# A change to a kernel

A Trainium2 kernel in raw Bass. Each change is traced through the code before it is run; then its result is given, and at the end why.

## The inputs

From the reference program:

~~~python
kernel_name = 'mk_lm_tower_d1_tok_ids1024_r4_bd6b4f'
~~~

The reference program's inputs, by name, type and shape:

~~~text
x: int32 [64, 128]
L0_tok_tw0: float32 [64, 256]
L0_tok_tw1: float32 [448, 256]
L0_tok_tw2: float32 [3584, 256]
L0_tok_tw3: float32 [46161, 256]
L0_tok_ts0: float32 [1, 256]
L0_tok_ts1: float32 [1, 256]
L0_tok_ts2: float32 [1, 256]
L0_tok_ts3: float32 [1, 256]
L0_attn_norm1_w: float32 [256]
L0_attn_in_proj_w: float32 [1064, 256]
L0_attn_conv_w: float32 [544, 1, 4]
L0_attn_conv_b: float32 [544]
L0_attn_A_param: float32 [8, 16]
L0_attn_dt_bias: float32 [8]
L0_attn_D_skip: float32 [8]
L0_attn_out_proj_w: float32 [256, 512]
L0_attn_out_proj_b: float32 [256]
L0_attn_norm2_w: float32 [256]
L0_attn_fc1_w: float32 [1024, 256]
L0_attn_fc1_b: float32 [1024]
L0_attn_fc2_w: float32 [256, 1024]
L0_attn_fc2_b: float32 [256]
L0_ffn_weight_int8: int8 [256, 256]
L0_ffn_weight_scale: float32 [256, 1]
L0_ffn_bias: float32 [256]
~~~

## The kernel

This version passes the check below. Parts that the changes do not touch are left out, as marked.

~~~python
from contextlib import ExitStack
import concourse.bass as bass
from concourse import mybir
from concourse.alu_op_type import AluOpType as ALU
ACT = mybir.ActivationFunctionType
AX = mybir.AxisListType
F32 = mybir.dt.float32
BF16 = mybir.dt.bfloat16
I32 = mybir.dt.int32
I8 = mybir.dt.int8
P = 128
SEQS, LEN, D = 64, 128, 256
KD = D // P
G = 4
GROUPS = SEQS // G
TOK = G * LEN
# ... lines 17 to 21 left out
TAPS = 4
# ... lines 23 to 39 left out
MAGIC = 12582912.0
# ... lines 41 to 48 left out
        self.sem, self.per = sem, per
    def at(self, g, k=None):
        return g * self.per + (self.per if k is None else k)
def build(nc, a, out):
    with ExitStack() as ctx:
        def sb(name, shape, dt=F32):
            return ctx.enter_context(nc.sbuf_tensor(name, shape, dt))
        def sem(name):
            return ctx.enter_context(nc.semaphore(name))
        def signal(name, per):
            return Signal(sem(name), per)
# ... lines 60 to 64 left out
        w_q = sb("w_q", [P, KD, D], BF16)
        ident = sb("ident", [P, P])
        ident_b = sb("ident_b", [P, P], BF16)
# ... lines 68 to 78 left out
        mu3 = sb("mu3", [P, SEQS])
# ... lines 80 to 87 left out
        def cn(name, rows=slice(0, P)):
            s, n = where[name]
            return cols[rows, s:s + n]
        bank = [ctx.enter_context(nc.psum_tensor(f"bank{i}", [P, 512], F32)) for i in range(8)]
# ... lines 92 to 112 left out
        def dve_scale_pair(dve, n):
            dve.wait_ge(gathered[2 * n // GATHERS], 16 * GATHERS)
            dve.wait_ge(ts_row, n + 1)
            dve.tensor_tensor(h[:, 2 * n * D:(2 * n + 2) * D], pair_bank[n % len(pair_bank)][:, :],
                              h[:, 2 * n * D:(2 * n + 2) * D], ALU.mult).then_inc(ts_used, 1)
        LATE_WEIGHTS = ((w_fc1, "w_fc1"), (w_out, "w_out"), (w_fc2, "w_fc2"), (fc2_b, "fc2_b"), (out_b, "out_b"))
        def rows(g, j=0, n=1):
            return h[:, bass.ds((g * G + j) * D, n * D)]
        with ExitStack() as part:
            def tmp(name, shape, dt=F32):
                return part.enter_context(nc.sbuf_tensor(name, shape, dt))
# ... lines 124 to 159 left out
            def _(sp):
                sp.dma_start(ids[:], a["ids_t"]).then_inc(ids_in, 16)
                sp.dma_start(ts4[:], a["ts"]).then_inc(const_in, 16)
                sp.dma_start(tsb[:], a["ts_rows"]).then_inc(const_in, 16)
                sp.dma_start(cols[:], a["cols"]).then_inc(const_in, 16)
                sp.dma_start(ident[:], a["ident"]).then_inc(const_in, 16)
                for n, (src, np_, nr, _) in enumerate(tiles):
                    if n >= RING:
                        sp.wait_ge(tile_read, n - RING + 1)
                    sp.dma_start(ring[n % RING][0:np_, 0:nr, :], src).then_inc(rows_in[n % RING], 16)
                for dst, name in LATE:
                    sp.dma_start(dst[:], a[name]).then_inc(w_late, 16)
            @block.gpsimd
            def _(pool):
# ... lines 174 to 182 left out
            def _(act):
# ... lines 184 to 194 left out
                for q in range(QUADS):
# ... lines 196 to 199 left out
                    act.activation(hot4[:, q % 2, :], bank[2 + q % 2][0:4, :], ACT.Copy).then_inc(hot_rows, 1)
# ... lines 201 to 209 left out
            def _(pe):
# ... lines 211 to 234 left out
                pe.transpose(bank[2][0:4, 0:P], tmax[:], ident[:]).then_inc(maxT, 1)
                pe.wait_ge(max_step, 3)
                pe.wait_ge(ones_made, 1)
                pe.matmul(bank[3][:, 0:4], ones[0:4, :], diag[:], start=True, stop=True).then_inc(maxT, 1)
            @block.vector
            def _(dve):
# ... lines 241 to 250 left out
                dve.tensor_scalar(hot[:, :, 0], ge[:, 1, :], -1.0, 1.0, ALU.mult, ALU.add).then_inc(hot_made, 1)
                for i in (1, 2):
                    dve.tensor_tensor(hot[:, :, i], ge[:, i, :], ge[:, i + 1, :], ALU.subtract).then_inc(hot_made, 1)
                dve.tensor_copy(hot[:, :, 3], ge[:, 3, :]).then_inc(hot_made, 1)
                dve.tensor_scalar(tok[:, 2, :], ge[:, 1, :], MAGIC, None, ALU.mult).then_inc(hot_made, 1)
# ... lines 256 to 260 left out
                dve.tensor_tensor(small[:, 2:4], small[:, 2:4], small[:, 0:2], ALU.add).then_inc(newton, 1)
# ... lines 262 to 272 left out
                def fold_rows(np_, tier, t, r0, nr):
                    acc = peak[0:np_, tier - 1, 0:nr, :]
# ... lines 275 to 312 left out
                dve.tensor_reduce(tmaxr[:, 0:1], bank[2][0:4, 0:P], AX.X, ALU.max).then_inc(max_step, 1)
                dve.wait_ge(max_step, 2)
                dve.tensor_scalar(diag[:], ident[0:4, 0:4], tmaxr[:, 0:1], None, ALU.mult).then_inc(max_step, 1)
                n = 4
                dve.wait_ge(maxT, 2)
                dve.tensor_scalar(small[:, 4:8], bank[3][:, 0:4], 1e-8, None, ALU.max).then_inc(tok_step, 1)
# ... lines 319 to 333 left out
        def sb(name, shape, dt=F32):
            return stage.enter_context(nc.sbuf_tensor(name, shape, dt))
# ... lines 336 to 368 left out
        half = sb("half", [P, G])
# ... lines 370 to 453 left out
        def dve_split_bias(dve):
            whole, rest, b3 = out_b, utok[:, 1, 0:D], bias3
# ... lines 456 to 460 left out
            dve.tensor_copy(b3[:], whole[:]).then_inc(halved, 1)
            dve.wait_ge(halved, 1)
            dve.tensor_tensor(rest[64:P], whole[64:P], b3[64:P], ALU.subtract).then_inc(halved, 1)
# ... lines 464 to 466 left out
            dve.tensor_tensor(rest[96:P], rest[96:P], b3[96:P], ALU.subtract).then_inc(halved, 1)
            dve.wait_ge(halved, 4)
            dve.tensor_copy(b3[96:P], rest[96:P]).then_inc(halved, 1)
        def pe_out_bias(pe, dst):
            pe.matmul(dst[:, :].rearrange("p (j c) -> p j c", j=2), pick[:],
                      bias3[:].unsqueeze(1).to_broadcast([P, 2, D]), start=True, stop=False,
                      skip_group_check=True)
        def dve_quantise(dve, g):
            tk = lambda i, j: tok[:, i, bass.ds(g * G + j, 1)]
            for j in range(G):
                dve.tensor_scalar(rows(g, j), rows(g, j), tk(0, j), tk(2, j), ALU.mult, ALU.add).then_inc(quant.sem, 1)
# ... lines 478 to 481 left out
        def dve_row_stats(dve, g):
# ... lines 483 to 491 left out
            dve.tensor_scalar(lnst[:, 0, :], mv[:, :, 1], 1e-5, None, ALU.add).then_inc(bn.sem, 1)
            dve.tensor_scalar(lnst[:, 3, :], mv[:, :, 1], 1.0 + 1e-6, 1e-11, ALU.mult, ALU.add).then_inc(bn.sem, 1)
            dve.tensor_scalar(lnst[:, 1, :], mv[:, :, 0], -1.0, None, ALU.mult).then_inc(bn.sem, 1)
        def pool_norm_factors(pool, g):
# ... lines 496 to 498 left out
            pool.tensor_tensor(lnst[:, 2, :], lnst[:, 0, :], half[:, 0:G], ALU.pow).then_inc(ln.sem, 1)
            pool.tensor_tensor(lnst[:, 6, :], lnst[:, 3, :], half[:, 0:G], ALU.pow).then_inc(ln.sem, 1)
            pool.wait_ge(ln.sem, ln.at(g, 2))
            pool.tensor_tensor(lnst[:, 7, :], lnst[:, 6, :], lnst[:, 1, :], ALU.mult).then_inc(ln.sem, 1)
            pool.tensor_copy(rs1[:, bass.ds(g * G, G)], lnst[:, 2, :]).then_inc(ln.sem, 1)
            pool.tensor_tensor(off1[:, bass.ds(g * G, G)], lnst[:, 1, :], lnst[:, 2, :], ALU.mult).then_inc(ln.sem, 1)
        def act_norm_rows(act, g):
# ... lines 506 to 510 left out
            for j in range(G):
                act.activation(xr[:, j, :], rows(g, j), ACT.Identity, bias=lnst[:, 7, j:j + 1],
                               scale=lnst[:, 6, j:j + 1]).then_inc(xr_ready.sem, 1)
# ... lines 514 to 524 left out
        def act_rows_T(act, g):
            for k in range(KD):
# ... lines 527 to 531 left out
                act.activation(xT[:, k, :], tb[k][:, :], ACT.Copy).then_inc(xT_ready.sem, 1)
# ... lines 533 to 547 left out
        def act_small_in(act, g):
# ... lines 549 to 554 left out
            act.activation(dt[:], dt_raw, ACT.Identity, bias=c("dt_bias")).then_inc(dt_in.sem, 1)
            act.activation(soft[:], dt_raw, ACT.Abs, bias=c("dt_bias")).then_inc(dt_in.sem, 1)
        def act_small_dt(act, g):
            act.preload_act_table_set("natural_log_exp_and_others")
            act.wait_ge(dt_in.sem, dt_in.at(g))
            act.activation(soft[:], soft[:], ACT.Exp, scale=-1.0).then_inc(dt_act.sem, 1)
            act.wait_ge(dt_act.sem, dt_act.at(g, 1))
            act.activation(soft[:], soft[:], ACT.Ln, bias=1.0).then_inc(dt_act.sem, 1)
# ... lines 563 to 567 left out
        def act_small_norm(act, g):
            act.wait_ge(ss_mm.sem, ss_mm.at(g))
            act.activation(bsq[:], tb[1][:, LEN:2 * LEN], ACT.Identity, bias=c("eps6")).then_inc(nrm_act.sem, 1)
        def act_small_rsqrt(act, g):
# ... lines 572 to 574 left out
            act.activation(nrm[:], nrm[:], ACT.Exp, scale=-0.5).then_inc(nrm_act.sem, 1)
        def dve_conv_small(dve, g):
            dve.wait_ge(tap0.sem, tap0.at(g))
            for i in range(1, TAPS):
                if i > 1:
                    dve.wait_ge(cv.sem, cv.at(g, i - 1))
                dve.scalar_tensor_tensor(bc[:, i:], tb[0][:, 0:LEN - i], c("bc_tap", TAPS - 1 - i), bc[:, i:],
                                         ALU.mult, ALU.add).then_inc(cv.sem, 1)
        def pe_ss(pe, g):
            pe.wait_ge(bc_sq.sem, bc_sq.at(g))
            pe.matmul(tb[1][:, LEN:2 * LEN], norm_sum[:], bsq[:], start=True, stop=True).then_inc(ss_mm.sem, 1)
# ... lines 586 to 591 left out
        def dve_bc(dve, g):
# ... lines 593 to 599 left out
            dve.scalar_tensor_tensor(nrm[:], bcd[:], 1.5, nrm[:], ALU.add, ALU.mult).then_inc(nrm_dve.sem, 1)
            dve.wait_ge(nrm_dve.sem, nrm_dve.at(g, 3))
            dve.tensor_tensor(bcd[:], bc[:], nrm[:], ALU.mult).then_inc(bc_ready.sem, 1)
        def sp_replicate(sp, g):
            sp.wait_ge(d_ready.sem, d_ready.at(g))
            if since(g):
                sp.wait_ge(d_in.sem, d_in.at(g - 1))
                sp.wait_ge(x_ready.sem, x_ready.at(g - 1))
            for j in range(G):
                sp.dma_start(d_rows[:, j, :], dd[SMALL * j:SMALL * j + HEADS, :]).then_inc(d_stored.sem, 16)
            sp.wait_ge(d_stored.sem, d_stored.at(g))
# ... lines 611 to 616 left out
            sp.wait_ge(bc_ready.sem, bc_ready.at(g))
            if since(g):
                sp.wait_ge(b_in.sem, b_in.at(g - 1))
                sp.wait_ge(c_in.sem, c_in.at(g - 1))
            for j in range(G):
                sp.dma_start(bc_rows[:, j, :], bcd[SMALL * j:SMALL * (j + 1), :]).then_inc(bc_stored.sem, 16)
            sp.wait_ge(bc_stored.sem, bc_stored.at(g))
            if since(g):
                sp.wait_ge(bk_ready.sem, bk_ready.at(g - 1))
                sp.wait_ge(kq.sem, kq.at(g - 1))
# ... lines 627 to 630 left out
        def act_rep(act, g, hgs):
# ... lines 632 to 636 left out
            for hg in hgs:
                for part, w in ((0, "omega"), (1, "neg_omega")):
                    act.activation(X2[:, :, part, hg * SC:(hg + 1) * SC], chunks(d_rep[:, hg, :]), ACT.Copy,
                                   scale=c(w, hg)).then_inc(x_ready.sem, 1)
# ... lines 641 to 649 left out
        def pool_recurrence(pool, g, steps):
# ... lines 651 to 656 left out
            for t in steps:
# ... lines 658 to 661 left out
                pool.tensor_tensor(Gs[:, t + 1, :, :], Gs[:, t, :, :], stp[:], ALU.add).then_inc(rec.sem, 1)
        def dve_last_steps(dve, g):
            for t in range(POOL_STEPS, CL):
# ... lines 665 to 667 left out
                dve.tensor_tensor(Gs[:, t + 1, :, :], Gs[:, t, :, :], stp[:], ALU.add).then_inc(rec.sem, 1)
        def dve_first_products(dve):
# ... lines 670 to 676 left out
            def spare(i, n):
                return qf[:, i * 512:i * 512 + n * 2 * LANES].rearrange("p (n a l) -> p n a l", a=2, l=LANES)
# ... lines 679 to 681 left out
            dve.tensor_tensor(im[2], X2[:, 0::2, :, :], X2[:, 1::2, :, :], ALU.add).then_inc(pair, 1)
            dve.wait_ge(pair, 1)
            dve.tensor_scalar(re[2], re[2], 1.0, None, ALU.add).then_inc(pair, 1)
            done = 3
            for k in (2, 4):
# ... lines 687 to 695 left out
                dve.tensor_tensor(im[2 * k], im[2 * k], spare(1, n), ALU.add).then_inc(pair, 1)
                dve.wait_ge(pair, done + 4)
                dve.tensor_tensor(re[2 * k], re[2 * k], cross, ALU.subtract).then_inc(pair, 1)
                done += 6
            for t in range(0, CL, 8):
# ... lines 701 to 707 left out
                dve.tensor_tensor(Gs[:, t + 8:t + 9, :, :], spare(0, 1), spare(1, 1), ALU.add).then_inc(pair, 1)
                done += 3
            for k in (4, 2):
# ... lines 711 to 717 left out
                dve.tensor_tensor(Gs[:, k:CL:2 * k, :, :], spare(0, n), spare(1, n), ALU.add).then_inc(pair, 1)
                done += 3
            dve.wait_ge(pair, done)
            dve.tensor_tensor(spare(0, CL // 2), X2[:, 0::2, :, :], Gs[:, 0:CL:2, ::-1, :], ALU.mult).then_inc(pair, 1)
# ... lines 722 to 734 left out
        def dve_keys(dve, g):
# ... lines 736 to 747 left out
            dve.tensor_tensor(rm_end[:], ends[:, 0, :], ends[:, 1, :], ALU.add).then_inc(kq.sem, 1)
# ... lines 749 to 758 left out
            dve.scalar_tensor_tensor(ends[:, 3, :], ends[:, 0, :], c("neg_part0"), ends[:, 3, :],
                                     ALU.mult, ALU.add).then_inc(kq.sem, 1)
# ... lines 761 to 771 left out
            dve.tensor_tensor(t1[:, 0], t1[:, 0], t1[:, 1], ALU.add).then_inc(kq.sem, 1)
# ... lines 773 to 777 left out
            dve.tensor_tensor(rm[:], sq4[:, :, 0, :], sq4[:, :, 1, :], ALU.add).then_inc(kq.sem, 1)
# ... lines 779 to 793 left out
        def act_u_tap0(act, g, tiles=range(UT)):
            for f in tiles:
# ... lines 796 to 798 left out
                act.activation(uT[:, f, :], pj[f][:, :], ACT.Identity, bias=c("u_bias", f),
                               scale=c("u_tap", f * TAPS + TAPS - 1)).then_inc(u_tap0.sem, 1)
        def dve_conv_u(dve, g, tiles):
            n = tiles[0] * (TAPS - 1)
            for i in range(1, TAPS):
                for f in tiles:
                    ps = pj[f][:, :].rearrange("p (s t) -> p s t", s=G)
                    acc = uT[:, f, :].rearrange("p (s t) -> p s t", s=G)
# ... lines 807 to 810 left out
                    dve.scalar_tensor_tensor(acc[:, :, i:], ps[:, :, 0:LEN - i],
                                             c("u_tap", f * TAPS + TAPS - 1 - i), acc[:, :, i:],
                                             ALU.mult, ALU.add).then_inc(u_cv.sem, 1)
# ... lines 814 to 848 left out
        def act_utok(act, g):
# ... lines 850 to 852 left out
            for j in range(G):
                act.wait_ge(u_T.sem, u_T.at(g, j + 1))
                act.activation(utok[:, j, :], tb[j % 2][:, :], ACT.Copy).then_inc(utok_ready.sem, 1)
        def act_layer_norm(act, g):
# ... lines 857 to 860 left out
            for j in range(G):
                act.activation(xl[:, j, :], rows(g, j), ACT.Identity, bias=off1[:, bass.ds(g * G + j, 1)],
                               scale=rs1[:, bass.ds(g * G + j, 1)]).then_inc(xl_ready.sem, 1)
        def dve_out_bias(dve, g):
            dve.wait_ge(xl_ready.sem, xl_ready.at(g))
            dve.tensor_tensor(xl[:], xl[:], out_b[:].unsqueeze(1).to_broadcast([P, G, D]), ALU.add) \
                .then_inc(xl_biased.sem, 1)
        def dve_fc2_bias(dve, g):
            dve.wait_ge(xl_ready.sem, xl_ready.at(g))
            dve.tensor_tensor(rows(g, 0, G).rearrange("p (j c) -> p j c", j=G),
                              rows(g, 0, G).rearrange("p (j c) -> p j c", j=G),
                              fc2_b[:].unsqueeze(1).to_broadcast([P, G, D]), ALU.add).then_inc(biased.sem, 1)
        score_bank = (tb[0], tb[1], pj[2], pj[3])
        def pe_scores(pe, g, hg):
# ... lines 875 to 883 left out
            for j in range(G):
                for ch in range(CH):
                    for hh in range(4):
                        own = slice(32 * hh, 32 * hh + 32)
                        t = j * LEN + ch * CL
# ... lines 889 to 891 left out
        def dve_mask(dve, g, hg, hh):
# ... lines 893 to 898 left out
            dve.tensor_tensor(MT[hh][:], score_bank[hh][:, :].rearrange("p (j t) -> p j t", j=G),
                              causal[:].rearrange("p c t -> p (c t)").unsqueeze(1).to_broadcast([P, G, LEN]),
                              ALU.mult).then_inc(m_ready.sem, 1)
        def pe_scan_out(pe, g, hg, pair):
            pe.wait_ge(m_ready.sem, m_ready.at(g, 4 * hg + (4 if hg and pair else 2 * pair + 2 + hg)))
            for j in range(G):
                for hh in (2 * pair, 2 * pair + 1):
                    head = 4 * hg + hh
                    last = pe.matmul(pj[head // 2][64 * (head % 2):64 * (head % 2) + 64, j * LEN:(j + 1) * LEN],
                                     utok[:, j, head * HP:(head + 1) * HP], MT[hh][:, j, :], start=True, stop=True)
            last.then_inc(y_mm.sem, 1)
        def dve_skip(dve, g, tiles):
            for f in tiles:
                dve.wait_ge(y_mm.sem, y_mm.at(g, f + 1))
                dve.scalar_tensor_tensor(uT[:, f, :], uT[:, f, :], c("d_skip", f), pj[f][:, :], ALU.mult, ALU.add) \
# ... lines 914 to 919 left out
        def pe_out(pe, g, bank, add_bias):
            pe.wait_ge(m_ready.sem, m_ready.at(g))
            if since(g) and bank is sbk:
# ... lines 923 to 925 left out
            for n in range(2):
                if add_bias:
                    pe_out_bias(pe, bank[n])
                for j in (2 * n, 2 * n + 1):
                    for f in range(UT):
                        if j == 0:
                            pe.wait_ge(yg_ready.sem, yg_ready.at(g, f + 1))
                        last = pe.matmul(bank[n][:, (j % 2) * D:(j % 2 + 1) * D], sz[:, f, j * LEN:(j + 1) * LEN],
                                         w_out[:, f, :], start=(f == 0 and not add_bias), stop=(f == UT - 1),
                                         skip_group_check=True)
                last.then_inc(o_mm.sem, 1)
        def dve_x2(dve, g, n, bank, biased_here):
# ... lines 938 to 942 left out
            dve.tensor_tensor(xl[:, 2 * n:2 * n + 2, :], bank[n][:, :].rearrange("p (j c) -> p j c", j=2),
                              xl[:, 2 * n:2 * n + 2, :], ALU.add).then_inc(x2_ready.sem, 1)
        def act_sum_squares(act, g, n):
# ... lines 946 to 948 left out
            for j in (2 * n, 2 * n + 1):
                act.activation(gl[n][:, (j % 2) * D:(j % 2 + 1) * D], xl[:, j, :], ACT.Square, scale=D ** -0.5,
                               accum_out=ssq[:, 0, j:j + 1]).then_inc(ssq_ready.sem, 1)
        def pool_rms(pool, g):
            pool.wait_ge(ssq_ready.sem, ssq_ready.at(g))
            pool.tensor_tensor(ssq[:, 1, :], ssq[:, 0, :], eps6[:], ALU.add).then_inc(rsq.sem, 1)
            pool.wait_ge(rsq.sem, rsq.at(g, 1))
            pool.tensor_tensor(ssq[:, 2, :], ssq[:, 1, :], half[:], ALU.pow).then_inc(rsq.sem, 1)
        def act_rms_rows(act, g, staged):
# ... lines 958 to 961 left out
            for j in range(G):
                act.activation(xr[:, j, :], xl[:, j, :], ACT.Copy, scale=ssq[:, 2, j:j + 1]).then_inc(xm_ready.sem, 1)
        def pe_mlp_T(pe, g):
            pe.wait_ge(xm_ready.sem, xm_ready.at(g))
            for k in range(KD):
                for j in range(G):
                    last = pe.matmul(sbk[k][:, j * LEN:(j + 1) * LEN], xr[:, j, k * P:(k + 1) * P], ident[:],
                                     start=(j == 0), stop=(j == G - 1), is_transpose=True, skip_group_check=True)
                last.then_inc(xm_T.sem, 1)
        def act_mlp_T(act, g):
            for k in range(KD):
                act.wait_ge(xm_T.sem, xm_T.at(g, k + 1))
                act.activation(mT[:, k, :], sbk[k][:, :], ACT.Copy).then_inc(xmT_ready.sem, 1)
        def act_seed(act, g):
            act.wait_ge(xmT_ready.sem, xmT_ready.at(g))
            act.wait_ge(x2_ready.sem, x2_ready.at(g))
            for n in range(2):
                act.activation(sbk[n][:, :].rearrange("p (j c) -> p j c", j=2), xl[:, 2 * n:2 * n + 2, :], ACT.Copy) \
                    .then_inc(seeded.sem, 1)
        def pe_fc1(pe, g, n, scanned):
# ... lines 982 to 988 left out
            for k in range(KD):
                last = pe.matmul(pj[n % 4][:, :], w_fc1[:, k, n * P:(n + 1) * P], mT[:, k, :],
                                 start=(k == 0), stop=(k == KD - 1))
            last.then_inc(f1_mm.sem, 1)
        def act_gelu(act, g, n):
# ... lines 994 to 998 left out
            act.activation(gl[n % LEAD][:], pj[n % 4][:, :], ACT.Gelu_apprx_tanh, bias=c("fc1_bias", n)) \
                .then_inc(gelu.sem, 1)
        def pe_fc2(pe, g, n):
# ... lines 1002 to 1004 left out
            for j in range(G):
                last = pe.matmul(sbk[j // 2][:, (j % 2) * D:(j % 2 + 1) * D], gl[n % LEAD][:, j * LEN:(j + 1) * LEN],
                                 w_fc2[:, n, :], start=False, stop=(n == FT - 1),
                                 skip_group_check=True)
# ... lines 1009 to 1011 left out
        def dve_h2(dve, g):
            dve.wait_ge(biased.sem, biased.at(g))
            for n in range(2):
                dve.wait_ge(f2_mm.sem, f2_mm.at(g, FT + n))
                dve.tensor_tensor(rows(g, 2 * n, 2), sbk[n][:, :], rows(g, 2 * n, 2), ALU.add) \
                    .then_inc(h2_ready.sem, 1)
        def dve_stats3(dve, g, j):
            if j == 0:
                dve.drain()
            dve.bn_stats(st3[:, j, :], rows(g, j)).then_inc(stats3.sem, 1)
        def dve_mean3(dve, g):
# ... lines 1023 to 1026 left out
            dve.tensor_copy(mu3[:, bass.ds(g * G, G)], mv3[:, :, 0]).then_inc(mu3_ready.sem, 1)
        def pool_rstd3(pool, g):
# ... lines 1029 to 1031 left out
            pool.tensor_tensor(lnst[:, 5, :], mv3[:, :, 1], eps5[:], ALU.add).then_inc(ln3.sem, 1)
            pool.wait_ge(ln3.sem, ln3.at(g, 1))
            pool.tensor_tensor(lnst[:, 5, :], lnst[:, 5, :], half[:, 0:G], ALU.pow).then_inc(ln3.sem, 1)
            pool.wait_ge(ln3.sem, ln3.at(g, 2))
            pool.tensor_tensor(back3[:], lnst[:, 5, :], minus[:], ALU.mult).then_inc(ln3.sem, 1)
            pool.tensor_copy(rs3[:, bass.ds(g * G, G)], lnst[:, 5, :])
# ... lines 1038 to 1040 left out
        def act_x3(act, g, staged):
# ... lines 1042 to 1045 left out
            for j in range(G):
                act.activation(tmp3[:, j, :], rows(g, j), ACT.Identity, bias=back3[:, j:j + 1],
                               scale=rs3[:, bass.ds(g * G + j, 1)]).then_inc(x3.sem, 1)
# ... lines 1049 to 1053 left out
        def dve_extremes(dve, g):
            ends3 = rows(g, 0, G).rearrange("p (j c) -> p j c", j=G)
# ... lines 1056 to 1059 left out
            dve.tensor_tensor(mx3[:], mx3[:], mv3[:, :, 0], ALU.subtract).then_inc(extreme, 1)
            dve.tensor_tensor(mn3[:], mv3[:, :, 0], mn3[:], ALU.subtract).then_inc(extreme, 1)
# ... lines 1062 to 1068 left out
        def turns(eng, turn):
# ... lines 1070 to 1073 left out
            with eng.Fori(4, GROUPS - 1) as g:
                turn(g, True, True, True, True, True)
            turn(GROUPS - 1, True, True, True, True, False)
            turn(GROUPS, False, True, True, True, False)
            turn(GROUPS + 1, False, False, True, True, False)
            turn(GROUPS + 2, False, False, False, True, False)
        def pe_warm(pe, dst, n):
            for _ in range(n):
                pe.matmul(dst[:, :], ident[:], w_out[:, 0:2, :].rearrange("p f c -> p (f c)"), start=True, stop=True,
                          skip_group_check=True)
        def pe_turn(pe):
            def turn(g, first, second, third, fourth, nxt):
# ... lines 1086 to 1092 left out
                if third:
                    if not second:
                        pe_warm(pe, pj[0], 5)
# ... lines 1096 to 1100 left out
                for n in range(FT + LEAD):
# ... lines 1102 to 1120 left out
                    if second and first and n == FT + 1:
                        if not third:
                            pe_warm(pe, sbk[0], 12)
                        pe_u_T(pe, p, g if first else None, 2)
                        pe_u_T(pe, p, g if first else None, 3)
                    if second and first and n == FT + 2:
                        pe_scores(pe, p, 0)
                        if not third:
                            pe_warm(pe, sbk[0], 4)
# ... lines 1130 to 1146 left out
                if not third and fourth:
                    pe_warm(pe, pj[0], 8)
            turns(pe, turn)
        def act_turn(act):
            def turn(g, first, second, third, fourth, nxt):
# ... lines 1152 to 1183 left out
                if fourth and third and not second:
                    act_x3(act, g - 3, GROUPS - 1)
# ... lines 1186 to 1215 left out
        def dve_turn(dve):
# ... lines 1217 to 1305 left out
            dve.memset(half[:], -0.5).then_inc(begun, 1)
# ... lines 1307 to 1327 left out
            pool_norm_factors(pool, 0)
            turns(pool, turn)
        with nc.Block() as block:
            @block.sync
            def _(sp):
                def turn(g, first, second, third, fourth, nxt):
                    if first:
                        sp_replicate(sp, g)
                turns(sp, turn)
            @block.tensor
            def _(pe):
                pe.wait_ge(w_late, 16 * len(LATE_WEIGHTS))
                pe_warm(pe, sbk[0], 10)
                pe.wait_ge(w_scaled, KD)
                pe.wait_ge(ts_used, PAIRS)
                pe_turn(pe)
            @block.scalar
            def _(act):
                act.wait_ge(w_late, 16 * len(LATE_WEIGHTS))
                for k in range(KD):
                    act.activation(w_fc1[:, k, :], w_fc1[:, k, :], ACT.Copy, scale=c("norm2", k)).then_inc(w_scaled, 1)
                act_turn(act)
            @block.vector
            def _(dve):
                dve_turn(dve)
            @block.gpsimd
            def _(pool):
                pool.wait_ge(begun, 1)
                pool.wait_ge(w_late, 16 * len(LATE_WEIGHTS))
                pool_turn(pool)
        stage.close()
# ... lines 1359 to 1415 stand in the diff
                pe.wait_ge(gm_max, 1)
# ... lines 1417 to 1521 stand in the diff
                dve.wait_ge(gm_T, 1)
                dve.tensor_reduce(xmax[0:1, 1:2], bank[0][0:1, 0:P], AX.X, ALU.max).then_inc(gm_max, 1)
                dve.wait_ge(gm_T, 2)
                dve.tensor_scalar(xmax[:, 2:3], bank[1][:, 0:1], 1.0 / 127.0, 1e-5, ALU.mult, ALU.max) \
                    .then_inc(xs_step, 1)
                dve.wait_ge(xs_step, 1)
                dve.reciprocal(xmax[:, 3:4], xmax[:, 2:3]).then_inc(xs_step, 1)
                dve.wait_ge(xs_step, 2)
                dve.tensor_scalar(rs_q[:], rs3[:], xmax[:, 3:4], None, ALU.mult).then_inc(xs_step, 1)
                dve.wait_ge(xs_step, 3)
# ... lines 1532 to 1575 stand in the diff
           L0_attn_fc2_w, L0_attn_fc2_b, L0_ffn_weight_int8, L0_ffn_weight_scale, L0_ffn_bias):
    import numpy as np
    import concourse.bacc as bacc
    from concourse.bass_utils import run_bass_kernel_spmd
    x = np.asarray(x)
    f = {n: np.asarray(v) for n, v in locals().items() if n.startswith("L0_")}
    def wide(w):
        return np.ascontiguousarray(w.reshape(-1, P, w.shape[1]).transpose(1, 0, 2))
    def tall(v):
        return v.reshape(-1, P).T
    def rows(v):
        return np.ascontiguousarray(np.broadcast_to(v.reshape(1, -1), (P, v.size)))
    def column(n):
        return np.zeros((P, n), np.float32)
    head, part, n = np.meshgrid(np.arange(4), np.arange(2), np.arange(NST), indexing="ij")
    head, part, n = head.ravel(), part.ravel(), n.ravel()
    A = f["L0_attn_A_param"]
    taps = f["L0_attn_conv_w"][:, 0, :]
    cols = {k: column(w) for k, w in COLUMNS}
    for hg in range(HG):
        cols["a_eff"][:, hg] = A[4 * hg + head, n]
    cols["norm1"][:] = tall(f["L0_attn_norm1_w"])
    cols["norm2"][:] = tall(f["L0_attn_norm2_w"])
    cols["bc_tap"][:] = np.tile(taps[DIN:], (G, 1))
    cols["bc_bias"][:, 0] = np.tile(f["L0_attn_conv_b"][DIN:], G)
    for j in range(G):
        cols["dt_bias"][SMALL * j:SMALL * j + HEADS, 0] = f["L0_attn_dt_bias"]
    cols["u_tap"][:] = taps[:DIN].reshape(UT, P, TAPS).transpose(1, 0, 2).reshape(P, UT * TAPS)
    cols["u_bias"][:] = tall(f["L0_attn_conv_b"][:DIN])
    cols["d_skip"][:] = tall(np.repeat(f["L0_attn_D_skip"], HP))
# ... lines 1606 to 1611 left out
    s, t = np.arange(P)[:, None, None], np.arange(LEN).reshape(1, CH, CL)
    ids = x.astype(np.int32) if x.dtype != np.int32 else x
    ts = np.concatenate([f[f"L0_tok_ts{i}"] for i in range(4)])
    arrays = {
# ... lines 1616 to 1618 left out
        "ts_rows": np.ascontiguousarray(np.broadcast_to(ts[None, 1:], (P, 3, D))),
        "cols": np.concatenate([cols[k] for k, _ in COLUMNS], axis=1),
        "ident": np.eye(P, dtype=np.float32),
# ... lines 1622 to 1627 left out
        "w_q": wide(f["L0_ffn_weight_int8"].T).view(np.int32),
        "out_b": rows(f["L0_attn_out_proj_b"]),
        "fc2_b": rows(f["L0_attn_fc2_b"]),
# ... lines 1631 to 1635 left out
    out = nc.dram_tensor("out", (SEQS, LEN, D), F32, kind="ExternalOutput").ap()
# ... lines 1637 to 1639 left out
~~~

## The check

Each version is built for the chip and then run in the instruction-level simulator with its race detector on. The run must end, and the outputs must be finite and agree with the reference within bounds. A version can fail by a data race, a semaphore race, a deadlock, NaN or inf, wrong values, a read of memory that it has not written, or a refusal by the build. The simulator fills memory that was never written with NaN and refuses most reads of bytes that still belong to an earlier tile.

## Change 1, to the kernel above

~~~diff
--- before.py
+++ after.py
@@ -1359,57 +1359,62 @@
         with ExitStack() as part:
             def tmp(name, shape, dt=F32):
                 return part.enter_context(nc.sbuf_tensor(name, shape, dt))
+            BUF = 4
+            DROWS = 2
+            AHEAD = 4
             f32q = [tmp(f"f32q{i}", [P, G, D]) for i in range(2)]
-            whole = [tmp(f"whole{i}", [P, G, D], BF16) for i in range(2)]
-            wholeT = [tmp(f"wholeT{i}", [P, KD, TOK], BF16) for i in range(2)]
+            whole = [tmp(f"whole{i}", [P, G, D], BF16) for i in range(BUF)]
+            wholeT = [tmp(f"wholeT{i}", [P, G, KD, LEN], BF16) for i in range(BUF)]
             accT = [tmp(f"accT{i}", [P, KD, TOK]) for i in range(2)]
-            res = [tmp(f"res{i}", [P, G, D]) for i in range(4)]
+            res = [tmp(f"res{i}", [P, G, D]) for i in range(BUF)]
             rs_q = tmp("rs_q", [P, SEQS])
             xmax = tmp("xmax", [P, 8])
             q_cols = tmp("q_cols", [P, 2, KD])
             off_q = tmp("off_q", [P, SEQS])
-            DROWS = G - 1
             q_cols_in = sem("q_cols_in")
             gm_max, gm_T, xs_step = sem("gm_max"), sem("gm_T"), sem("xs_step")
             rq = signal("rq", DROWS)
             centred = signal("centred", 1)
             rounded = signal("rounded", 2)
-            whole_T = signal("whole_T", 1)
-            wT_ready = signal("wT_ready", 1)
+            turned = [sem(f"turned{i}") for i in range(BUF)]
             acc_mm = signal("acc_mm", KD)
             accT_ready = signal("accT_ready", KD)
             out_T = signal("out_T", 2)
             res_ready = signal("res_ready", 2)
-            stored = [signal(f"stored{i}", 16) for i in range(2)]
+            stored = [sem(f"stored{i}") for i in range(BUF)]
             last_stored = sem("last_stored")
             out_v = out.rearrange("b t c -> t b c")
+            acc = [bank[2:4], bank[4:6]]
+            back = [bank[6:8], bank[0:2]]
+            def nth(g):
+                return 16 * (g // BUF + 1)
             block = part.enter_context(nc.Block())
-            def twice(eng, body):
-                body(0, 0, 0)
-                body(1, 1, 0)
-                with eng.Fori(1, GROUPS // 2) as i:
-                    body(i * 2, 0, i)
-                    body(i * 2 + 1, 1, i)
-            def later(i):
-                return not isinstance(i, int) or i > 0
             @block.sync
             def _(sp):
-                def store(g, b, i):
+                def turn_in(g):
+                    if g >= BUF:
+                        sp.wait_ge(acc_mm.sem, acc_mm.at(g - BUF))
+                    sp.wait_ge(rounded.sem, rounded.at(g))
+                    sp.dma_start(wholeT[g % BUF][:].rearrange("p j k t -> p (j k) t"),
+                                 whole[g % BUF][:].rearrange("p j c -> p (j c)"),
+                                 transpose=True).then_inc(turned[g % BUF], 16)
+                def store(g):
                     sp.wait_ge(res_ready.sem, res_ready.at(g))
-                    sp.dma_start(out_v[:, bass.ds(g * G, G), :], res[b][:]).then_inc(stored[b].sem, 16)
+                    sp.dma_start(out_v[:, g * G:(g + 1) * G, :], res[g % BUF][:]).then_inc(stored[g % BUF], 16)
                 sp.dma_start(q_cols[:], a["q_cols"]).then_inc(q_cols_in, 16)
-                store(0, 0, 0)
-                store(1, 1, 0)
-                with sp.Fori(1, GROUPS // 2 - 1) as i:
-                    store(i * 2, 0, i)
-                    store(i * 2 + 1, 1, i)
+                for g in range(GROUPS):
+                    turn_in(g)
+                    if g >= AHEAD:
+                        store(g - AHEAD)
+                for g in range(GROUPS - AHEAD, GROUPS - 2):
+                    store(g)
                 for g in (GROUPS - 2, GROUPS - 1):
                     for n in range(2):
                         sp.wait_ge(res_ready.sem, res_ready.at(g, n + 1))
                         sp.dma_start(out_v[:, g * G + 2 * n:g * G + 2 * n + 2, :],
-                                     res[2 + g % 2][:, 2 * n:2 * n + 2, :]).then_inc(last_stored, 16)
-                for b in range(2):
-                    sp.wait_ge(stored[b].sem, stored[b].at(GROUPS // 2 - 2))
+                                     res[g % BUF][:, 2 * n:2 * n + 2, :]).then_inc(last_stored, 16)
+                for g in range(GROUPS - BUF - 2, GROUPS - 2):
+                    sp.wait_ge(stored[g % BUF], nth(g))
                 sp.wait_ge(last_stored, 4 * 16)
             @block.tensor
             def _(pe):
@@ -1417,105 +1422,66 @@
                 pe.transpose(bank[0][0:1, 0:P], xmax[:, 0:1], ident[:]).then_inc(gm_T, 1)
                 pe.wait_ge(gm_max, 2)
                 pe.matmul(bank[1][:, 0:1], ones[0:1, :], xmax[0:1, 1:2], start=True, stop=True).then_inc(gm_T, 1)
-                rowsT = [bank[x][:, :].bitcast(BF16) for x in range(2)]
-                acc = [bank[2:4], bank[4:6]]
-                back = bank[6:8]
-                def turn_in(g, b):
-                    pe.wait_ge(rounded.sem, rounded.at(g))
-                    for k in range(KD):
-                        for j in range(G):
-                            last = pe.transpose(rowsT[b][:, k * TOK + j * LEN:k * TOK + (j + 1) * LEN],
-                                                whole[b][:, j, k * P:(k + 1) * P], ident_b[:])
-                    last.then_inc(whole_T.sem, 1)
-                def multiply(g, b, i):
-                    pe.wait_ge(wT_ready.sem, wT_ready.at(g))
-                    if later(i):
+                def spare(g, n):
+                    for _ in range(n):
+                        pe.matmul(acc[g % 2][0][:, :], ident_b[:], w_q[:].rearrange("p k c -> p (k c)"),
+                                  start=True, stop=True, skip_group_check=True)
+                def multiply(g):
+                    pe.wait_ge(turned[g % BUF], nth(g))
+                    if g >= 2:
                         pe.wait_ge(accT_ready.sem, accT_ready.at(g - 2))
                     for n in range(KD):
                         for k in range(KD):
-                            last = pe.matmul(acc[b][n][:, :], w_q[:, k, n * P:(n + 1) * P], wholeT[b][:, k, :],
+                            last = pe.matmul(acc[g % 2][n][:, :], w_q[:, k, n * P:(n + 1) * P],
+                                             wholeT[g % BUF][:, :, k, :],
                                              start=(k == 0), stop=(k == KD - 1))
                         last.then_inc(acc_mm.sem, 1)
-                def turn_back(g, b, i):
+                def turn_back(g):
                     pe.wait_ge(accT_ready.sem, accT_ready.at(g))
-                    if later(i) or b:
-                        pe.wait_ge(res_ready.sem, res_ready.at(g - 1))
+                    if g >= 2:
+                        pe.wait_ge(res_ready.sem, res_ready.at(g - 2))
                     for half in range(2):
                         for j in (0, 1):
                             for n in range(KD):
                                 t = (2 * half + j) * LEN
-                                last = pe.transpose(back[half][:, j * D + n * P:j * D + (n + 1) * P],
-                                                    accT[b][:, n, t:t + LEN], ident[:])
+                                last = pe.transpose(back[g % 2][half][:, j * D + n * P:j * D + (n + 1) * P],
+                                                    accT[g % 2][:, n, t:t + LEN], ident[:])
                         last.then_inc(out_T.sem, 1)
-                pe_warm(pe, back[0], 2)
-                turn_in(0, 0)
-                turn_in(1, 1)
-                multiply(0, 0, 0)
-                turn_in(2, 0)
-                multiply(1, 1, 0)
-                turn_back(0, 0, 0)
-                turn_in(3, 1)
-                multiply(2, 0, 1)
-                turn_back(1, 1, 0)
-                with pe.Fori(2, GROUPS // 2 - 1) as i:
-                    turn_in(i * 2, 0)
-                    multiply(i * 2 - 1, 1, i)
-                    turn_back(i * 2 - 2, 0, i)
-                    turn_in(i * 2 + 1, 1)
-                    multiply(i * 2, 0, i)
-                    turn_back(i * 2 - 1, 1, i)
-                turn_in(GROUPS - 2, 0)
-                multiply(GROUPS - 3, 1, 1)
-                turn_back(GROUPS - 4, 0, 1)
-                turn_in(GROUPS - 1, 1)
-                multiply(GROUPS - 2, 0, 1)
-                turn_back(GROUPS - 3, 1, 1)
-                multiply(GROUPS - 1, 1, 1)
-                turn_back(GROUPS - 2, 0, 1)
-                turn_back(GROUPS - 1, 1, 1)
+                spare(0, 24)
+                multiply(0)
+                multiply(1)
+                for g in range(2, GROUPS):
+                    turn_back(g - 2)
+                    spare(g, 3)
+                    multiply(g)
+                turn_back(GROUPS - 2)
+                turn_back(GROUPS - 1)
             @block.scalar
             def _(act):
-                def centre(g, b, i):
-                    if later(i):
+                def centre(g):
+                    if g >= 2:
                         act.wait_ge(rounded.sem, rounded.at(g - 2))
-                    act.activation(f32q[b][:, G - 1, :], rows(g, G - 1), ACT.Identity,
-                                   bias=off_q[:, bass.ds(g * G + G - 1, 1)],
-                                   scale=rs_q[:, bass.ds(g * G + G - 1, 1)]).then_inc(centred.sem, 1)
-                def take_T(g, b, i):
-                    if later(i):
-                        act.wait_ge(acc_mm.sem, acc_mm.at(g - 2))
-                    act.wait_ge(whole_T.sem, whole_T.at(g))
-                    act.activation(wholeT[b][:].rearrange("p k t -> p (k t)"), bank[b][:, :].bitcast(BF16),
-                                   ACT.Copy).then_inc(wT_ready.sem, 1)
-                def scale(g, b, i):
-                    if later(i):
+                    for j in range(DROWS, G):
+                        s = g * G + j
+                        last = act.activation(f32q[g % 2][:, j, :], rows(g, j), ACT.Identity,
+                                              bias=off_q[:, s:s + 1], scale=rs_q[:, s:s + 1])
+                    last.then_inc(centred.sem, 1)
+                def scale(g):
+                    if g >= 2:
                         act.wait_ge(out_T.sem, out_T.at(g - 2))
                     for n in range(KD):
                         act.wait_ge(acc_mm.sem, acc_mm.at(g, n + 1))
-                        act.activation(accT[b][:, n, :], bank[2 * b + 2 + n][:, :], ACT.Identity,
+                        act.activation(accT[g % 2][:, n, :], acc[g % 2][n][:, :], ACT.Identity,
                                        scale=q_cols[:, 0, n:n + 1], bias=q_cols[:, 1, n:n + 1]) \
                             .then_inc(accT_ready.sem, 1)
                 act.wait_ge(q_cols_in, 16)
                 act.wait_ge(xs_step, 5)
-                centre(0, 0, 0)
-                centre(1, 1, 0)
-                take_T(0, 0, 0)
-                centre(2, 0, 1)
-                take_T(1, 1, 0)
-                scale(0, 0, 0)
-                centre(3, 1, 1)
-                take_T(2, 0, 1)
-                scale(1, 1, 0)
-                with act.Fori(2, GROUPS // 2) as i:
-                    centre(i * 2, 0, i)
-                    take_T(i * 2 - 1, 1, i)
-                    scale(i * 2 - 2, 0, i)
-                    centre(i * 2 + 1, 1, i)
-                    take_T(i * 2, 0, i)
-                    scale(i * 2 - 1, 1, i)
-                take_T(GROUPS - 1, 1, 1)
-                scale(GROUPS - 2, 0, 1)
-                scale(GROUPS - 1, 1, 1)
+                for g in range(AHEAD):
+                    centre(g)
+                for g in range(GROUPS):
+                    scale(g)
+                    if g + AHEAD < GROUPS:
+                        centre(g + AHEAD)
             @block.vector
             def _(dve):
                 dve.tensor_reduce(xmax[:, 0:1], gmax[:], AX.X, ALU.max).then_inc(gm_max, 1)
@@ -1532,44 +1498,34 @@
                 dve.scalar_tensor_tensor(off_q[:], mu3[:], -1.0, rs_q[:], ALU.mult, ALU.mult).then_inc(xs_step, 1)
                 dve.wait_ge(q_cols_in, 16)
                 dve.tensor_scalar(q_cols[:, 0, :], q_cols[:, 0, :], xmax[:, 2:3], None, ALU.mult).then_inc(xs_step, 1)
-                def round_rows(g, b, i):
+                def round_rows(g):
                     for j in range(DROWS):
-                        dve.tensor_scalar(f32q[b][:, j, :], rows(g, j), mu3[:, bass.ds(g * G + j, 1)],
-                                          rs_q[:, bass.ds(g * G + j, 1)], ALU.subtract, ALU.mult).then_inc(rq.sem, 1)
-                    if later(i):
-                        dve.wait_ge(whole_T.sem, whole_T.at(g - 2))
+                        s = g * G + j
+                        dve.tensor_scalar(f32q[g % 2][:, j, :], rows(g, j), mu3[:, s:s + 1],
+                                          rs_q[:, s:s + 1], ALU.subtract, ALU.mult).then_inc(rq.sem, 1)
+                    if g >= BUF:
+                        dve.wait_ge(turned[g % BUF], nth(g - BUF))
+                    dve.wait_ge(rq.sem, rq.at(g))
                     for n in range(2):
-                        dve.wait_ge(rq.sem, rq.at(g, min(DROWS, 2 * n + 2)))
                         if n:
                             dve.wait_ge(centred.sem, centred.at(g))
                         s = slice(2 * n, 2 * n + 2)
-                        dve.tensor_scalar(whole[b][:, s, :], f32q[b][:, s, :], MAGIC, MAGIC,
+                        dve.tensor_scalar(whole[g % BUF][:, s, :], f32q[g % 2][:, s, :], MAGIC, MAGIC,
                                           ALU.add, ALU.subtract).then_inc(rounded.sem, 1)
-                def add_rows(g, b, i, fresh=False):
-                    if later(i) and not fresh:
-                        dve.wait_ge(stored[b].sem, stored[b].at(i - 1))
+                def add_rows(g):
+                    if g >= BUF:
+                        dve.wait_ge(stored[g % BUF], nth(g - BUF))
                     for n in range(2):
                         dve.wait_ge(out_T.sem, out_T.at(g, n + 1))
-                        dve.tensor_tensor(res[b + 2 if fresh else b][:, 2 * n:2 * n + 2, :].rearrange("p j c -> p (j c)"),
-                                          bank[6 + n][:, :], rows(g, 2 * n, 2), ALU.add) \
+                        dve.tensor_tensor(res[g % BUF][:, 2 * n:2 * n + 2, :].rearrange("p j c -> p (j c)"),
+                                          back[g % 2][n][:, :], rows(g, 2 * n, 2), ALU.add) \
                             .then_inc(res_ready.sem, 1)
-                round_rows(0, 0, 0)
-                round_rows(1, 1, 0)
-                round_rows(2, 0, 1)
-                round_rows(3, 1, 1)
-                add_rows(0, 0, 0)
-                round_rows(4, 0, 2)
-                add_rows(1, 1, 0)
-                with dve.Fori(2, GROUPS // 2 - 1) as i:
-                    round_rows(i * 2 + 1, 1, i)
-                    add_rows(i * 2 - 2, 0, i - 1)
-                    round_rows(i * 2 + 2, 0, i + 1)
-                    add_rows(i * 2 - 1, 1, i - 1)
-                round_rows(GROUPS - 1, 1, 1)
-                add_rows(GROUPS - 4, 0, GROUPS // 2 - 2)
-                add_rows(GROUPS - 3, 1, GROUPS // 2 - 2)
-                add_rows(GROUPS - 2, 0, GROUPS // 2 - 1, True)
-                add_rows(GROUPS - 1, 1, GROUPS // 2 - 1, True)
+                for g in range(GROUPS):
+                    round_rows(g)
+                    if g >= AHEAD:
+                        add_rows(g - AHEAD)
+                for g in range(GROUPS - AHEAD, GROUPS):
+                    add_rows(g)
 def kernel(x, L0_tok_tw0, L0_tok_tw1, L0_tok_tw2, L0_tok_tw3, L0_tok_ts0, L0_tok_ts1, L0_tok_ts2, L0_tok_ts3,
            L0_attn_norm1_w, L0_attn_in_proj_w, L0_attn_conv_w, L0_attn_conv_b, L0_attn_A_param, L0_attn_dt_bias,
            L0_attn_D_skip, L0_attn_out_proj_w, L0_attn_out_proj_b, L0_attn_norm2_w, L0_attn_fc1_w, L0_attn_fc1_b,
~~~

### Trace

1. The hunks in order.
 - Allocation: BUF=4, DROWS=2, AHEAD=4. `whole` and `wholeT` go to four slots, `wholeT` becoming [P, G, KD, LEN]. `res` stays at four. The `turned` and `stored` semaphores are per slot, `whole_T` and `wT_ready` go, `acc` is banks 2-3 / 4-5, and `back` is banks 6-7 / 0-1.
 - SP: a DMA transpose per group, and stores in an unrolled loop.
 - PE: the PE transposes into banks 0-1 go, `spare` matmuls come, and `multiply` reads a strided `wholeT`.
 - ACT: `centre` handles rows 2 and 3, `take_T` goes, and `scale` stays.
 - DVE: two rows per group, rounding into `whole[g % 4]`, and additions from `back[g % 2]`.

2. Space. `whole` and `wholeT` slots are 4*256*2 = 2048 bytes each. Two more of each add 8 KiB. The block's large tensors are 8+8+8+8+16 = 48 KiB. `h` takes 64*256*4 = 64 KiB. `stage.close()` has already released the middle stage. The left-out persistent tensors prevent a full total, but the growth is small.

3. Transpose operands. The source is `whole[g % BUF][:].rearrange("p j c -> p (j c)")`, [128, 1024] BF16. The destination is [128, 8, 128]. The Trainium skill on DMA requires an HWDGE issuer, an SBUF destination, a 2-byte dtype, a partition count that is a multiple of 16, 32-byte alignment and no accumulate. SP, SBUF, BF16 and 128 partitions meet it. Slot sizes are multiples of 32 bytes, though the base address is not printed. Source column a*128+p with a = j*2+k is column k*128+p of row j. If the blocked output is out[p, a, t] = in[t, a*128+p], then `wholeT[p, j, k, t]` holds channel k*128+p of token t in sequence j. That is what `w_q[:, k, ...]` needs as its contraction partner. The destination shape has exactly the blocks that this reading needs.

4. Do two transposes in flight corrupt each other? The same skill page puts the hazard between different descriptor streams. All transposes here are issued from SP, which is one stream, and the stores are plain DMAs. Closed.

5. The `whole` slot. For g=0: DVE writes, `rounded` reaches 2, and SP waits `rounded.at(0)`=2 before transposing. For g=4: DVE waits `turned[0]` >= nth(0) = 16, so the DMA has finished reading slot 0. For g=15: slot 3 waits nth(11) = 48, supplied by groups 3, 7, 11. Closed by `dve.wait_ge(turned[g % BUF], nth(g - BUF))`.

6. The `wholeT` slot. PE waits `turned[g % BUF]` at nth(g), which is all 16 engine increments. The next transpose into slot 0, g=4, waits `acc_mm.at(0)`=2. Could increments for g=4 fill the wait of g=0? No: they are issued only after `acc_mm.at(0)`, which follows that PE wait. DVE's wait for turned group 0 also comes before `rounded.at(4)`, which SP needs. No semaphore race.

7. `f32q`. DVE writes rows 0 and 1, and `rq.at(g)` = 2g+2 matches two increments. ACT writes rows 2 and 3 with one increment on the last. Is row 2 covered? Group 0's two activations are on ACT's queue, which the Trainium skill's PSUM page calls strict FIFO, and the increment is attached to the later engine instruction. Whether the detector credits the earlier one rests on in-order completion. Nothing printed contradicts that, so a small doubt stays. Reuse: `centre(2)` waits `rounded.at(0)`=2·1, after both roundings have read buffer 0. DVE's rewrite of rows 0-1 in `round_rows(g)` follows its own wait on `rq.at(g - 1)`, whose increments are on DVE instructions issued after the roundings of group g - 2, so its older reads are covered. The second rounding waits `centred.at(g)`=g+1.

8. Parameters. `centre` reads `off_q` and `rs_q` after `xs_step` reaches 5, which includes the `off_q` write. `round_rows` uses `rs_q` after `dve.wait_ge(xs_step, 3)`. Rows 0-1 compute (x-mu)*rs, rows 2-3 x*rs+off, the same quantity up to rounding.

9. The `acc` banks. `spare(0, 24)` writes bank 2 while the maximum uses banks 0 and 1. Stationary `ident_b` is [128,128] BF16 and moving `w_q` is [128,512] BF16, output 512 FP32, one bank. For g=2, `spare(2, 3)` overwrites bank 2 after `turn_back(0)` waited `accT_ready.at(0)`=2, so ACT has read banks 2-3. `multiply(2)` then clears with start=True. `scale(2)` waits `acc_mm.at(2, 1)`=5, and the spares do not increment it. For g=15 the bank is 4, freed by `accT_ready.at(13)`. While ACT reads the first bank of a pair, PE writes the second. No conflict.

10. Is the moving operand legal? `wholeT[g % BUF][:, :, k, :]` is [128, 4, 128] with step 256 between blocks and unit step inside: 512 elements against an output of [128,512]. Partitions stay in dim 0. The shapes differ in rank but agree in count and order. `pe_out_bias` shapes its output to match a 3-D operand, so a builder that compares ranks would refuse here. No printed rule says it does. This remains a risk for H.

11. The `back` banks. `turn_back(1)` writes banks 0-1, which DVE read for the global maximum. It follows `accT_ready.at(1)`, produced by ACT after `xs_step` 5, which is later than DVE's reads of both banks. For g=2, `res_ready.at(0)`=2 frees banks 6-7. For g=15, `res_ready.at(13)` frees banks 0-1. DVE reading half 0 meets PE writing half 1 in another bank.

12. `accT`. `scale(2)` waits `out_T.at(0)`=2 before overwriting buffer 0. PE reads after `accT_ready.at(g)`. Closed.

13. `res` and stores. `add_rows(4)` waits `stored[0]`>=16, and store(4) needs `res_ready.at(4)`, so increments cannot mix. `add_rows(14)` waits `stored[2]`>=nth(10)=48 from groups 2, 6, 10. Final waits, groups 10-13: slots 2 and 3 at 48, slots 0 and 1 at 64 from groups 0,4,8,12 and 1,5,9,13. Four half stores give `last_stored` 64. Every group is stored once.

14. Deadlock, first trips. ACT runs centre 0-3; centre(2) needs round(0), which needs only centre(0). SP transposes 0-3, PE multiplies 0 and 1, and ACT does scale(0), then centre(4) after rounded(2). DVE round(4) needs turned(0) and centre(4), then add(0) needs turn_back(0), already before multiply(2). PE turn_back(2) needs add(0). SP turn_in(4) needs acc_mm(0) and round(4).

15. Middle, g=8. PE turn_back(6) needs add(4), behind round(8). That needs centre(8), behind scale(4), and turned(4). scale(4) needs turn_back(2) and multiply(4). All are older than turn_back(6). multiply(8) needs turn_in(8), behind store(3), which needs add(3), behind round(7). add(4) needs stored(0), which SP issued after turn_in(4). No cycle.

16. Tail. turn_back(14) needs add(12), which needs stored(8) and out_T(12); out_T(12) comes before multiply(14). add(15) needs stored(11), issued after turn_in(15), and that needs acc_mm(11) and round(15). add(14) needs out_T(14) from turn_back(14). The tail drains.

17. Weighing. No missing wait, wrong count or cycle was found. The riskiest new access is PE reading the DMA-transposed slot, closed by `pe.wait_ge(turned[g % BUF], nth(g))`. What remains is builder acceptance of the transpose form and of the 3-D moving operand against a 2-D output. The forecast is a pass.

Verdict before the run: it passes the check (chance of passing: 82 in 100).

### Result

The version passed the check.

## Why change 1 passed

A near version failed with a data race:

~~~text
PsumBankConflict: PSUM bank conflict (core 0): DVE READ(bank6) and the earlier PE WRITE(bank6) both use PSUM bank 6, partitions 0-31, and nothing orders them: the earlier instruction is PE instruction #3806 and engine DVE is only synchronized with PE instructions through #3799.
Prior Instruction I-7590 :  PE Matmult out=[dt.float32@bank6_set:[[512, 128], [1, 512]]] in=[dt.float32@w_out_set:[[1024, 128], [1, 512]], dt.float32@ident_set:[[128, 128], [1, 128]]] start_tensor_calc=True stop_tensor_calc=True tile_size=(128, 128) tile_position=(0, 0) 
[cut]
~~~

From that version to this one:

~~~diff
--- before.py
+++ after.py
@@ -1423,4 +1423,8 @@
                 pe.wait_ge(gm_max, 2)
                 pe.matmul(bank[1][:, 0:1], ones[0:1, :], xmax[0:1, 1:2], start=True, stop=True).then_inc(gm_T, 1)
+                def spare(g, n):
+                    for _ in range(n):
+                        pe.matmul(acc[g % 2][0][:, :], ident_b[:], w_q[:].rearrange("p k c -> p (k c)"),
+                                  start=True, stop=True, skip_group_check=True)
                 def multiply(g):
                     pe.wait_ge(turned[g % BUF], nth(g))
@@ -1444,10 +1448,10 @@
                                                     accT[g % 2][:, n, t:t + LEN], ident[:])
                         last.then_inc(out_T.sem, 1)
-                pe_warm(pe, acc[1][0], 12)
+                spare(0, 24)
                 multiply(0)
                 multiply(1)
                 for g in range(2, GROUPS):
                     turn_back(g - 2)
-                    pe_warm(pe, back[g % 2][0], 3)
+                    spare(g, 3)
                     multiply(g)
                 turn_back(GROUPS - 2)
~~~

The easiest place to break is the filler matmul between `turn_back(g - 2)` and `multiply(g)`: the bank it writes must have no reader left. `spare(g, 3)` writes `acc[g % 2][0]`, bank 2 or 4. Its last reader is ACT's `scale(g - 2)`, and PE has already passed `pe.wait_ge(accT_ready.sem, accT_ready.at(g))` inside `turn_back(g - 2)`. The junk is then replaced by `multiply(g)` with `start=(k == 0)`, and the spares increment nothing, so `scale(g)` cannot read early.

The near version used `pe_warm(pe, back[g % 2][0], 3)`, which writes the bank that `turn_back(g - 2)` has just filled. The only PE semaphore that `add_rows(g - 2)` waits for is `out_T`, whose increments come before the fillers, so nothing orders its read with them.

The message names PE #3806, a matmul on `w_out` and `ident` into bank 6, while DVE is ordered only through #3799. A likely reading is the end of half 0 at #3799, four transposes of half 1, then three fillers ending at #3806. The ordering gap comes from the code and message; the Trainium skill's PSUM page gives the rule that two engines must not access one bank and quadrant at once. Besides the conflict, the filler could overwrite rows not yet added.

On a chip. No chip run of this version is shown, and a pass in the simulator leaves that open.

The trace in hindsight. The forecast was right. Step 9 decided it: it traced `spare(2, 3)` to bank 2, found it freed by `accT_ready.at(0)`=2, and noted that `multiply(2)` restarts with start=True. Step 11 covers the DVE read of `back`. The pass settles, for the build and simulator, the doubts of steps 3, 7 and 10: the blocked transpose and its alignment, one `centred` increment for two activations, and the 3-D moving operand against a 2-D output. Step 3's output order was read off the destination shape, a guess until the values agreed. Step 2 gave no full space total, because tensors are left out; the build settles that the allocation fits.

To carry over. When filler matmuls are added to keep PE busy, check that their target bank's last reader has already been waited for on PE and that the next real use overwrites it with a fresh start. A bank just handed to another engine by an increment is not free.
